# A change to a kernel

A Trainium2 kernel in Tile for eight cores. Each change is traced through the code before it is run; then its result is given, and at the end why.

## The inputs

From the reference program:

~~~python
kernel_name = 'mk_seq_preln_d1_jaxref_r8_300691'
~~~

The reference program's inputs, by name, type and shape, before any split over the cores:

~~~text
L0_attn_x: bfloat16 [16, 256, 128]
L0_attn_W_qkv: bfloat16 [128, 384]
L0_attn_ln_gamma: bfloat16 [8]
L0_attn_ln_beta: bfloat16 [8]
L0_attn_W_proj: bfloat16 [128, 128]
L0_attn_b_proj: bfloat16 [128]
L0_ffn_Wqkv: bfloat16 [6, 128, 3072]
L0_ffn_q_scale: bfloat16 [6, 64]
L0_ffn_k_scale: bfloat16 [6, 64]
L0_ffn_Wo: bfloat16 [6, 1024, 128]
L0_ffn_ln_g: bfloat16 [6, 128]
L0_ffn_ln_b: bfloat16 [6, 128]
L0_ffn_W1: bfloat16 [6, 128, 682]
L0_ffn_b1: bfloat16 [6, 682]
L0_ffn_W2: bfloat16 [6, 341, 128]
L0_ffn_b2: bfloat16 [6, 128]
~~~

## The kernel

This version passes the check below. Parts that the changes do not touch are left out, as marked.

~~~python
# ... lines 1 to 4 stand in the diff
BF = mybir.dt.bfloat16
F32 = mybir.dt.float32
A = mybir.AluOpType
F = mybir.ActivationFunctionType
# ... lines 9 to 16 stand in the diff
def input_shard_spec():
    return {"L0_attn_x": (("core_a", "core_b", "hbm"), None, None)}
def _tables():
    half = np.arange(0, 64, 2, dtype=np.float64)
    inv_freq = 1.0 / 10000.0 ** (half / 64)
    t = np.arange(T, dtype=np.float64)
    ang = inv_freq[:, None] * t[None, :]
    base = (half + 0.4 * 64) / (1.4 * 64)
    power = (t - T // 2) / 16
    sc = base[:, None] ** power[None, :]
    c = np.cos(ang)
    tn = np.sin(ang) / c
    perm = np.arange(T).reshape(2, 4, 32).transpose(0, 2, 1).reshape(-1)
    ctab = np.stack([c * sc, (c / sc)[:, perm]], 1) * 1024.0
    ctab = np.tile(ctab, (4, 1, 1)).reshape(128, 2 * T)
    tk = tn[:, perm]
    ttab = np.tile(np.stack([tn, -tn, tk, -tk], 1), (4, 1, 1)).reshape(128, 4 * T)
    p = np.arange(128)
    ident = np.eye(128)
    bd8 = (p[:, None] // 8 == p[None, :] // 8) / 8.0
    j = np.arange(32)
    oneh = (j[None, :] % 4 == p[:, None] // 32) * 1.0
    a = np.arange(32)
    own = np.where(a[None, :] >= p[:, None] % 32, 0.0, -1e30)
    nxt = np.where(a[None, :] <= p[:, None] % 32, 0.0, -1e30)
    mask = np.concatenate([own, nxt], 1)
    hm = np.stack([((p // 8) % 4 == cc) * 1.0 for cc in range(4)], 1)
    onesc = np.stack([np.tile(((np.arange(32) // 8) == cc) * 1.0, (128, 1)) for cc in range(4)], 1).reshape(128, 128)
    parts = dict(ident=ident, hm=hm, bd8=bd8, onesc=onesc, oneh=oneh, mask=mask, ctab=ctab, ttab=ttab)
    off, o = {}, 0
    for k, v in parts.items():
        off[k] = (o, v.shape[1])
        o += v.shape[1]
    return np.concatenate([np.asarray(v, np.float32) for v in parts.values()], 1), off
# ... lines 51 to 62 stand in the diff
                 P="sqk", rb="sqq")
    TWO = ("fa", "fb", "ba", "bb", "bc", "xs", "xf", "vk")
# ... lines 65 to 97 stand in the diff
        self.vi = {}
        r = 0
        def put(name, n, src, cols=(0, 128)):
            nonlocal r
            self.vi[name] = r
            g.dma_start(out=vec[r : r + n, cols[0] : cols[1]], in_=src)
            r += n
        self.vi["qs"] = r
        for qk, key in enumerate(("L0_ffn_q_scale", "L0_ffn_k_scale")):
# ... lines 107 to 113 stand in the diff
        put("lnb", 6, ins["L0_ffn_ln_b"][:, :])
        for ag in range(2):
# ... lines 116 to 149 stand in the diff
        self.L = {}
    def setup1(self):
# ... lines 152 to 158 stand in the diff
        nv = self.nv
        ct, dt, a0 = self.tabs
# ... lines 161 to 172 stand in the diff
        for j in range(2):
            nc.vector.tensor_copy(selr[:, :, j], idv[:, :, j, 0:4].rearrange("p c r -> p r c").unsqueeze(3)
                                  .broadcast_to((128, 4, 2, 64)))
        self.c["selb"] = selb[:].rearrange("p a b c -> p (a b c)")
        self.c["selr"] = selr[:].rearrange("p a b c d -> p (a b c d)")
# ... lines 178 to 212 stand in the diff
        self.L[l] = dict(W=W, Wo=Wo, W1=W1, W2=W2)
    def prep_layer(self, l):
        nc = self.nc
# ... lines 216 to 229 stand in the diff
                nc.tensor.matmul(pb[0:k, ag * 3 + c : ag * 3 + c + 1], W1[:, ag * DI + o : ag * DI + o + k],
                                 self.vTb[:, self.vi["lnb"] + l : self.vi["lnb"] + l + 1], start=True, stop=True)
        vi = self.vi["b1_00"] + l
        bv = b1[:].rearrange("p (a c) -> p a c", a=2)
        pbv = pb[:, 0:6].rearrange("p (a c) -> p a c", a=2)
        vv = self.vT[:, vi : vi + 31 : 6].rearrange("p (a c) -> p a c", a=2)
# ... lines 236 to 258 stand in the diff
        nc.tensor.matmul(xc[:, 0:T], self.c["cen"], xb, start=True, stop=True)
        sq = self.w(b, "lnsq", [T])
        self.act(sq[:], xc[:, 0:T], F.Square)
        va = self.ps()
        nc.tensor.matmul(va[:, 0:T], self.c["ones"], sq[:], start=True, stop=True)
# ... lines 264 to 269 stand in the diff
        else:
            nc.vector.scalar_tensor_tensor(out, xc[:, 0:T], g, rs[:], A.mult, A.mult)
    def attn0(self, b):
        nc, c = self.nc, self.c
        px = self.ps(dt=BF, shape=(128, 1024))
        for t in range(2):
            nc.tensor.transpose(px[:, 128 * t : 128 * t + 128], self.xin[:, 2 * b + t, :], c["ident"])
        xT = self.w(b, "xT", [T], F32)
        nc.vector.tensor_copy(xT[:], px[:, 0:T])
        xb = self.w(b, "xb", [T])
        nc.vector.tensor_copy(xb[:], px[:, 0:T])
        z = self.w(b, "z", [T])
        self.ln(b, xb[:], lambda xc, rs: nc.vector.tensor_tensor(z[:], xc, rs, A.mult))
        yield
        gam = self.v0[:, 0:1]
        bet = self.v0[:, 1:2]
        qn = []
        for qk in range(2):
            pq = self.ps()
            nc.tensor.matmul(pq[:, 0:T], self.W0c[:, qk].rearrange("p h d -> p (h d)"), z[:], start=True, stop=True)
            sq = self.w(b, f"q0s{qk}", [T])
            self.act(sq[:], pq[:, 0:T], F.Square)
            pv = self.ps()
            nc.tensor.matmul(pv[:, 0:T], c["bd8"], sq[:], start=True, stop=True)
            lg = self.w(b, f"q0l{qk}", [T], F32)
            self.act(lg[:], pv[:, 0:T], F.Ln, bias=1e-5)
            rs = self.w(b, f"q0r{qk}", [T], F32)
            self.act(rs[:], lg[:], F.Exp, scale=-0.5)
            q = self.w(b, f"q0n{qk}", [T])
            nc.vector.scalar_tensor_tensor(q[:], pq[:, 0:T], gam, rs[:], A.mult, A.mult)
            qn.append(q)
        q = self.w(b, "q0f", [T])
        nc.vector.tensor_scalar(q[:], qn[0][:], bet, None, A.add)
        km = self.w(b, "k0m", [4, T])
        hmf = self.hmf
        for cc in range(4):
            nc.vector.tensor_scalar(km[:, cc], qn[1][:], bet, hmf[:, cc : cc + 1], A.add, A.mult)
        Vm = self.Vm[b]
        for w2 in range(2):
            pv = self.ps()
            nc.tensor.matmul(pv[:, 0:128], z[:, 128 * w2 : 128 * w2 + 128], self.W0[:, 256:384], start=True, stop=True)
            for cc in range(4):
                nc.scalar.activation(
                    Vm[:, w2, cc].rearrange("p (R k) -> p R k", R=4)[:, :, 8 * cc : 8 * cc + 8],
                    pv[:, 0:128].rearrange("p (R k) -> p R k", R=4)[:, :, 8 * cc : 8 * cc + 8], F.Copy)
        yield
        P = self.w(b, "P", [4, 4, 2, 64])
        for Rp in range(2):
            S = [self.ps("so") for _ in range(2)]
            for cc in range(4):
                for w2 in range(2):
                    for u in range(2):
                        for Ri in range(2):
                            R = 2 * Rp + Ri
                            t0 = 128 * w2 + 64 * u
                            nc.tensor.matmul(S[Ri][64 * u : 64 * u + 64, (cc * 2 + w2) * 64 : (cc * 2 + w2) * 64 + 64],
                                             km[32 * R : 32 * R + 32, cc, t0 : t0 + 64],
                                             q[32 * R : 32 * R + 32, t0 : t0 + 64], start=True, stop=True)
            for Ri in range(2):
                self.act(P[:, 2 * Rp + Ri].rearrange("p a b c -> p (a b c)"), S[Ri][:], F.Exp)
        yield
        O = [self.ps("so") for _ in range(2)]
        for od in range(2):
            for w2 in range(2):
                for cc in range(4):
                    for R in range(4):
                        for u in range(2):
                            col = od * 128 + w2 * 64
                            lh = Vm[64 * u : 64 * u + 64, w2, cc, 32 * R : 32 * R + 32] if od == 0 else \
                                c["onesc"][64 * u : 64 * u + 64, 32 * cc : 32 * cc + 32]
                            nc.tensor.matmul(O[u][32 * R : 32 * R + 32, col : col + 64], lh,
                                             P[64 * u : 64 * u + 64, R, cc, w2, :], start=cc == 0, stop=cc == 3)
        On = self.w(b, "O0n", [2, 2, 64])
        for u in range(2):
            lg = self.w(b, f"o0l{u}", [128], F32)
            self.act(lg[:], O[u][:, 128:256], F.Ln)
            rs = self.w(b, f"o0r{u}", [128], F32)
            self.act(rs[:], lg[:], F.Exp, scale=-1.0)
            nc.vector.tensor_tensor(On[:, :, u], O[u][:, 0:128].rearrange("p (w q) -> p w q", w=2),
                                    rs[:].rearrange("p (w q) -> p w q", w=2), A.mult)
        y = self.ps()
        nc.tensor.matmul(y[:, 0:T], self.Wp0[:], On[:].rearrange("p a b c -> p (a b c)"), start=True, stop=True)
        x1 = self.w(b, "x1", [T], F32)
        bp = self.v0[:, 2:3]
        nc.vector.scalar_tensor_tensor(x1[:], y[:, 0:T], bp, xT[:], A.add, A.add)
        x1b = self.w(b, "x1b", [T])
        nc.vector.scalar_tensor_tensor(x1b[:], y[:, 0:T], bp, xT[:], A.add, A.add)
        yield
# ... lines 358 to 361 left out
        def skew(xc, rs):
            nc.vector.tensor_tensor(xf[0:64, 0:T], xc[0:64, :], rs[0:64, :], A.mult)
            nc.vector.tensor_tensor(xf[64:128, 1 : T + 1], xc[64:128, :], rs[64:128, :], A.mult)
# ... lines 365 to 368 left out
    def layer(self, b, l):
        nc, c = self.nc, self.c
        L = self.L[l]
# ... lines 372 to 374 left out
        raw = [self.w(b, "rawq", [4, 2, T]), self.w(b, "rawk", [4, 2, T])]
# ... lines 376 to 378 left out
        def rawp(qk):
            for g in range(4):
                pq = self.ps("ev")
# ... lines 382 to 387 left out
                eng = nc.vector if qk == 1 else nc.gpsimd
                r2 = raw[qk][:, g].rearrange("p h t -> p (h t)")
                eng.tensor_tensor(sq[qk][:, g].rearrange("p h t -> p (h t)"), r2, r2, A.mult)
        def rmsp(qk):
            with self.hp(200 if qk == 1 else 100):
# ... lines 393 to 400 left out
                self.act(rr[:], lg[:], F.Exp, scale=-0.5)
                for g2 in range(2):
                    pr = self.ps()
                    for gi in range(2):
                        g = 2 * g2 + gi
                        nc.tensor.matmul(pr[:, gi * T : gi * T + T], c["selb"][:, 128 * g : 128 * g + 128], rr[:],
                                         start=True, stop=True)
                    nc.vector.scalar_tensor_tensor(
                        rC[qk][:, 2 * g2 : 2 * g2 + 2], pr[:].rearrange("p (g t) -> p g t", g=2), 1e12 / 1024,
                        c["ctab"][:, qk * T : qk * T + T].unsqueeze(1).broadcast_to((128, 2, T)), A.min, A.mult)
        vq = self.w(b, "vq", [4, 2, T])
        def rotp(qk, G):
            gs = slice(2 * G, 2 * G + 2)
            u = raw[qk]
            v = vq[:, gs] if qk == 0 else self.w(b, "vk", [2, 2, T])[:]
            tt = c["ttab"][:, 2 * T * qk : 2 * T * qk + 2 * T].rearrange("p (h t) -> p h t", h=2)
            if qk == 0 and G == 1:
                for g in (2, 3):
                    nc.gpsimd.tensor_tensor(u[:, g], raw[qk][:, g], rC[qk][:, g].unsqueeze(1).broadcast_to((128, 2, T)), A.mult)
                    nc.gpsimd.tensor_tensor(vq[:, g, ::-1], u[:, g], tt, A.mult)
                return
            nc.vector.tensor_tensor(u[:, gs], raw[qk][:, gs], rC[qk][:, gs].unsqueeze(2).broadcast_to((128, 2, 2, T)), A.mult)
            nc.vector.tensor_tensor(v[:, :, ::-1], u[:, gs], tt.unsqueeze(1).broadcast_to((128, 2, 2, T)), A.mult)
            if qk == 1:
                nc.vector.tensor_tensor(kr[:, gs], u[:, gs], v, A.add)
                for r in range(4):
                    nc.sync.dma_start(
                        out=self.kbd[b][32 * r : 32 * r + 32, gs, :, :, r].rearrange("p g h w t -> p (g h w) t"),
                        in_=kr[32 * r : 32 * r + 32, gs].rearrange("p g h (w t) -> p (g h w) t", w=2))
        rawp(1)
        yield
        rawp(0)
        yield
        rmsp(1)
        yield
        V = self.w(b, "V", [8, 4, 64])
        Wv = L["W"][:, 2048:3072].rearrange("p (g r d) -> p r g d", g=4, r=4)
        for w2 in range(4):
            pv = self.ps("ev")
            for wi in range(2):
                w = 2 * w2 + wi
                for r in range(4):
                    nc.tensor.matmul(pv[32 * r : 32 * r + 32, wi * 256 : wi * 256 + 256].rearrange("p (g d) -> p g d", g=4),
                                     xs[:, 32 * w : 32 * w + 32], Wv[:, r], start=True, stop=True)
            self.act(V[:, 2 * w2 : 2 * w2 + 2].rearrange("p w g d -> p (w g d)"), pv[:], F.Copy)
        rotp(1, 0)
        yield
        rotp(1, 1)
        rmsp(0)
        yield
        rotp(0, 0)
        yield
        rotp(0, 1)
        yield
# ... lines 455 to 460 stand in the diff
                for h in range(2):
                    for q in (raw[0], vq):
                        nc.tensor.matmul(S[:, 64 * w : 64 * w + n],
                                         self.kbd[b][:, g, h, w // 4].rearrange("p r (a w) -> p (r a) w", w=4)[:, :, w % 4],
                                         q[:, g, h, 32 * w : 32 * w + n], start=False,
                                         stop=(w == 7 and h == 1 and q is vq), skip_group_check=True)
            self.act(P[:, g].rearrange("p w t -> p (w t)"), S[:], F.Exp, scale=8.0)
            if g == 1:
                yield
        dn = self.ps()
# ... lines 471 to 476 left out
        rec = self.w(b, "rec", [T])
        with self.hp():
            self.act(lg[:], dn[:, 0:T], F.Ln)
            self.act(rec[:], lg[:], F.Exp, scale=-1.0)
        yield
        rb = self.w(b, "rb", [4, 2, T])
        for r in range(4):
            pr = self.ps("ev")
            for j in range(2):
                nc.tensor.matmul(pr[:, j * T : j * T + T], c["selr"][:, 128 * (2 * r + j) : 128 * (2 * r + j) + 128],
                                 rec[:], start=True, stop=True)
            self.act(rb[:, r], pr[:].rearrange("p (j t) -> p j t", j=2), F.Copy)
        On = self.On[b]
        for rp in range(2):
            O = [self.ps("so") for _ in range(2)]
            for j in range(2):
                for w in range(8):
                    n = 64 if w < 7 else 32
                    for ri in range(2):
                        for cc in range(2):
                            g, r = 2 * cc + j, 2 * rp + ri
                            nc.tensor.matmul(O[ri][64 * cc : 64 * cc + 64, j * T + 32 * w : j * T + 32 * w + n],
                                             V[32 * r : 32 * r + 32, w, g, :], P[32 * r : 32 * r + 32, g, w, 0:n],
                                             start=w == 0, stop=w == 7, skip_group_check=True)
            for ri in range(2):
                r = 2 * rp + ri
                nc.vector.tensor_tensor(On[:, r, :, 1 : T + 1], O[ri][:].rearrange("p (j t) -> p j t", j=2), rb[:, r], A.mult)
        yield
        y = self.ps()
        WoV = L["Wo"][:].rearrange("p r j n -> p (r j) n")
        for r in range(4):
            for j in range(2):
                for hf in range(2):
                    nc.tensor.matmul(y[64 * hf : 64 * hf + 64, 0 : T + 1], WoV[:, j * 4 + r, 64 * hf : 64 * hf + 64],
                                     On[:, r, j, 1 - hf : 258 - hf], start=(r == 0 and j == 0), stop=(r == 3 and j == 1))
        xs2 = self.w(b, "xs", [T + 1])
        xa = self.w(b, "xa", [T + 1], F32)
        with self.hp():
            nc.vector.tensor_tensor(xs2[:], y[:, 0 : T + 1], self.xf[b][:], A.add)
        nc.vector.tensor_tensor(xa[:], y[:, 0 : T + 1], self.xf[b][:], A.add)
        xn = self.w(b, "xn", [T])
        with self.hp():
            self.ln(b, xs2[:, 0:T], xn[:], self.vT[:, self.vi["lng"] + l : self.vi["lng"] + l + 1])
        yield
        ge = self.w(b, "ge", [3, T])
        hh = self.hh[b]
        pf = []
        with self.hp():
            for ci, (o, k) in enumerate(CH):
# ... lines 526 to 540 stand in the diff
                for hf in range(2):
                    nc.tensor.matmul(y2[64 * hf : 64 * hf + 64, 0 : T + 1], L["W2"][0:k2, ci, 64 * hf : 64 * hf + 64],
                                     hh[0:k2, ci, 1 - hf : 258 - hf], start=ci == 0, stop=ci == 2)
            xsn = self.w(b, "xs", [T + 1])
            nc.vector.tensor_tensor(xsn[:], y2[:, 0 : T + 1], xa[:], A.add)
        xf = self.w(b, "xf", [T + 1], F32)
        nc.vector.tensor_tensor(xf[:], y2[:, 0 : T + 1], xa[:], A.add)
        self.xf[b], self.xs[b] = xf, xsn
        yield
    def fin(self, b):
        nc = self.nc
        xo = self.w(b, "xo", [T])
        xf, x1 = self.xf[b], self.x1[b]
        nc.vector.tensor_tensor(xo[0:64, :], xf[0:64, 0:T], x1[0:64, :], A.add)
        nc.vector.tensor_tensor(xo[64:128, :], xf[64:128, 1 : T + 1], x1[64:128, :], A.add)
        for t in range(2):
            pt = self.ps(dt=BF, shape=(128, 1024))
            nc.tensor.transpose(pt[:, 0:128], xo[:, t::2], self.c["ident"])
            nc.vector.tensor_copy(self.mine[:, b, t], pt[:, 0:128])
        yield
    def stream(self, b):
        at = self.attn0(b)
        with self.hp(400 if b == 0 else 0):
            next(at)
        if b == 0:
            self.setup1()
        yield
        with self.hp(400 if b == 0 else 0):
            next(at)
        yield
        if b == 0:
            self.setup2()
            self.load_layer(0)
            with self.hp(400):
                next(at)
            yield
            self.setup3()
            with self.hp(400):
                next(at)
# ... lines 580 to 596 stand in the diff
    def run(self):
# ... lines 598 to 625 stand in the diff
                              in_=every.rearrange("p r (b f) -> p r b f", b=2))
def kernel(tc: tile.TileContext, ins: dict, outs: list) -> None:
    K(tc, ins, outs).run()
~~~

## The check

Each version is built for the chip and then run in the instruction-level simulator with its race detector on. The run must end, and the outputs must be finite and agree with the reference within bounds. A version can fail by a data race, a semaphore race, a deadlock, NaN or inf, wrong values, a read of memory that it has not written, or a refusal by the build. The simulator fills memory that was never written with NaN and refuses most reads of bytes that still belong to an earlier tile. Tile gives a tile its slot at its first write; tiles of one tag take their slots in the order in which the code first writes them, while other ready work may be reordered; a deadlock over slots is found when the kernel is built. The race detector takes semaphore waits and drains, with what follows from them, as order. Queue order serves between TensorE's matmuls and transposes, except in the row-tile case below; on another engine it does not order a compute instruction's write after an earlier compute instruction's read, whatever the distance. It also counts as data races, when nothing orders them, two engines on one PSUM bank and 32-partition quadrant, reads included; two matmuls from different row tiles of one tiling mode into one bank and quadrant; and two Pool instructions in which different Q7 cores both read or both write the same 16 partitions, the cores being counted from each operand's start partition. A wait on an engine's compute instruction covers its earlier compute instructions. Most reads of SBUF or PSUM bytes last written under another tensor's name are refused, padding included.

## Change 1, to the kernel above

~~~diff
--- before.py
+++ after.py
@@ -1,4 +1,4 @@
-import math
+from contextlib import nullcontext
 import numpy as np
 import concourse.tile as tile
 from concourse import mybir
@@ -9,8 +9,8 @@
 LNEXP = "natural_log_exp_and_others"
 GELU = "gelu_and_others"
 DEPTH = 6
-OFFSET = 1
-PAUSE = 6
+BIAS = 18.0
+PSUM = {"ev": 2, "so": 3, "ms": 3}
 T = 256
 DI = 341
 CH = ((0, 128), (128, 128), (256, 85))
@@ -51,12 +51,324 @@
 def _npbf(x):
     import ml_dtypes
     return x.astype(ml_dtypes.bfloat16)
+LN_FUNCS = (F.Ln, F.Exp)
+BW = {"SP": 0.05, "ACT": 0.05, "POOL": 0.5}
+def _side(t):
+    out, cur = [], None
+    for tok in t.replace("(", " ( ").replace(")", " ) ").split():
+        if tok == "(":
+            cur = []
+        elif tok == ")":
+            out.append(cur)
+            cur = None
+        elif cur is not None:
+            cur.append(tok)
+        else:
+            out.append([tok])
+    return out
+def _rearrange(arr, pat, **sizes):
+    lhs, rhs = (_side(t) for t in pat.split("->"))
+    dims = []
+    for grp, n in zip(lhs, arr.shape):
+        known = 1
+        for x in grp:
+            known *= sizes.get(x, 1)
+        for x in grp:
+            if x not in sizes:
+                sizes[x] = n // known
+        dims += grp
+    arr = arr.reshape([sizes[x] for x in dims])
+    order = [x for grp in rhs for x in grp]
+    arr = arr.transpose([dims.index(x) for x in order])
+    return arr.reshape([int(np.prod([sizes[x] for x in grp])) for grp in rhs])
+class View:
+    def __init__(self, tile_, arr, ops):
+        self.tile, self.arr, self.ops = tile_, arr, ops
+    @property
+    def shape(self):
+        return self.arr.shape
+    def __getitem__(self, i):
+        return View(self.tile, self.arr[i], self.ops + [lambda v: v[i]])
+    def rearrange(self, p, **k):
+        return View(self.tile, _rearrange(self.arr, p, **k), self.ops + [lambda v: v.rearrange(p, **k)])
+    def unsqueeze(self, i):
+        return View(self.tile, np.expand_dims(self.arr, i), self.ops + [lambda v: v.unsqueeze(i)])
+    def broadcast_to(self, sh):
+        return View(self.tile, np.broadcast_to(self.arr, sh), self.ops + [lambda v: v.broadcast_to(sh)])
+    def bitcast(self, dt):
+        return View(self.tile, self.arr[:, ::2], self.ops + [lambda v: v.bitcast(dt)])
+    def real(self):
+        v = self.tile.get()
+        for f in self.ops:
+            v = f(v)
+        return v
+class Lazy:
+    def __init__(self, make, shape, dtype, name):
+        self.make, self.shape, self.dtype, self.name, self.t = make, list(shape), dtype, name, None
+        self.arr = np.arange(int(np.prod(shape)), dtype=np.int32).reshape(self.shape)
+        self.row = int(np.prod(self.shape[1:]))
+    def __getitem__(self, i):
+        return View(self, self.arr[i], [lambda v: v[i]])
+    def get(self):
+        if self.t is None:
+            self.t = self.make()
+        return self.t
+class Op:
+    __slots__ = ("eng", "fn", "dur", "preds", "succs", "npred", "ready", "prio", "start", "end", "tab", "mark", "bias",
+                 "alloc", "mode", "dma", "idx", "tiles")
+class Rec:
+    def __init__(self, nc):
+        self.nc = nc
+        self.ops, self.acc = [], {}
+        self.psum, self.rot, self.tag_of = {}, {}, {}
+        self.mark, self.bias = None, 0.0
+        for name, eng in (("vector", "DVE"), ("scalar", "ACT"), ("tensor", "PE"), ("gpsimd", "POOL"), ("sync", "SP")):
+            setattr(self, name, Eng(self, eng, getattr(nc, name)))
+    def tile(self, t, tag, bufs, psum):
+        name = t.name
+        if psum:
+            self.psum[name] = tag
+        else:
+            self.rot.setdefault((tag, bufs), []).append(name)
+    @staticmethod
+    def region(v):
+        a = v.arr
+        f = a[0] % v.tile.row
+        return v.tile.name, int(a.flat[0]) // v.tile.row, int(a[-1].flat[0]) // v.tile.row + 1, int(f.min()), int(f.max()) + 1
+    def add(self, eng, obj, m, a, k):
+        aps = [x for x in list(a) + list(k.values()) if isinstance(x, View)]
+        out = k["out"] if "out" in k else a[0]
+        op = Op()
+        op.idx, op.eng, op.mark, op.bias = len(self.ops), eng, self.mark, self.bias
+        self.mark = None
+        real = lambda x: x.real() if isinstance(x, View) else x
+        op.fn = lambda: getattr(obj, m)(*[real(x) for x in a], **{n: real(x) for n, x in k.items()})
+        op.preds, op.succs, op.tiles = {}, [], set()
+        op.tab = op.alloc = op.mode = op.dma = None
+        free = int(np.prod(out.shape[1:]))
+        isps = lambda x: x.tile.name in self.psum
+        anyps = any(isps(x) for x in aps)
+        if m == "dma_start":
+            op.dur = BW[eng]
+            n = int(np.prod(out.shape)) * 2
+            op.dma = n / 180e3 if "kbd" in out.tile.name else n / 330e3
+        elif eng == "PE":
+            kk, mm = a[1].shape[0], a[1].shape[-1]
+            q = lambda v: 32 if v <= 32 else 64 if v <= 64 else 128
+            op.mode = (q(kk), q(mm))
+            op.dur = max(0.026, free / 2400 + 0.003)
+        elif eng == "ACT":
+            op.dur = (0.051 if isps(a[1]) else 0.092) + free / 1200
+            if any(isinstance(k.get(x), View) for x in ("bias", "scale")):
+                op.dur += 0.093
+            f = a[2]
+            op.tab = "G" if f == F.Gelu else "L" if f in LN_FUNCS else None
+        elif eng == "DVE":
+            bf = all(x.tile.dtype == BF for x in aps) and not anyps
+            sp = 1.0
+            if bf and m == "tensor_tensor":
+                sp = 2.0
+            elif bf and m in ("tensor_copy", "tensor_scalar", "memset"):
+                sp = 4.0
+            elif m == "reciprocal":
+                sp = 0.125
+            op.dur = 0.065 + free / 960 / sp
+        else:
+            op.dur = 0.03 + free / 1200 if m == "memset" else 0.09 + 2 * free / 1000
+        for x in aps:
+            wr = x is out
+            name, p0, p1, f0, f1 = self.region(x)
+            op.tiles.add(name)
+            lst = self.acc.setdefault(name, [])
+            for (q0, q1, g0, g1, o, w) in lst:
+                if (wr or w) and o is not op and p0 < q1 and q0 < p1 and f0 < g1 and g0 < f1:
+                    self.edge(o, op, raw=w)
+            lst.append((p0, p1, f0, f1, op, wr))
+            if name in self.psum and len(lst) == 1:
+                op.alloc = name
+        self.ops.append(op)
+        return op
+    def edge(self, a, b, raw=True):
+        if a.dma is not None:
+            lat = ("d", 0)
+        elif a.eng == b.eng:
+            lat = 0.0 if a.eng == "PE" or not raw else 0.13
+        else:
+            lat = 0.18
+        cur = b.preds.get(a.idx)
+        if cur is None or (isinstance(cur, float) and (isinstance(lat, tuple) or lat > cur)):
+            b.preds[a.idx] = lat
+    def schedule(self):
+        ops = self.ops
+        for (tag, bufs), names in self.rot.items():
+            for i in range(bufs, len(names)):
+                prev = self.acc.get(names[i - bufs], [])
+                nxt = self.acc.get(names[i], [])
+                if not nxt:
+                    continue
+                for x in prev:
+                    for y in nxt:
+                        if x[4] is not y[4] and (y[5] or y is nxt[0]):
+                            self.edge(x[4], y[4], raw=False)
+        for o, nx in zip(ops, ops[1:]):
+            o.succs = []
+            if o.mark == "mask":
+                for p, lat in nx.preds.items():
+                    if p != o.idx:
+                        o.preds.setdefault(p, lat)
+        ops[-1].succs = []
+        for o in ops:
+            o.npred = len(o.preds)
+            for p, lat in o.preds.items():
+                ops[p].succs.append((o, lat))
+        full = lambda o, lat: (2.3 + o.dma) if isinstance(lat, tuple) else lat
+        indeg = [o.npred for o in ops]
+        order = [o for o in ops if o.npred == 0]
+        for o in order:
+            for s2, _ in o.succs:
+                indeg[s2.idx] -= 1
+                if indeg[s2.idx] == 0:
+                    order.append(s2)
+        assert len(order) == len(ops)
+        for o in reversed(order):
+            o.prio = o.dur + max([full(o, lat) + s2.prio for s2, lat in o.succs], default=0.0)
+        for o in ops:
+            o.prio += o.bias
+            o.ready = 0.0
+        left = {}
+        for o in ops:
+            for t in o.tiles:
+                if t in self.psum:
+                    left[t] = left.get(t, 0) + 1
+        slots = {tag: [0.0] * n for tag, n in PSUM.items()}
+        tend = {}
+        avail = {e: [] for e in ("DVE", "ACT", "PE", "POOL", "SP")}
+        free = {e: 0.0 for e in avail}
+        for o in ops:
+            if o.npred == 0:
+                avail[o.eng].append(o)
+        rem = [o.npred for o in ops]
+        table, gleft, dmafree = "L", 0, 1.0
+        lastmode = None
+        out = []
+        n = 0
+        INF = 1e18
+        while n < len(ops):
+            best = None
+            for e, lst in avail.items():
+                t_e, cand = INF, None
+                for o in lst:
+                    r = o.ready
+                    if o.alloc is not None:
+                        sl = slots[self.psum[o.alloc]]
+                        r = max(r, min(sl)) if sl else INF
+                    if o.tab is not None and table == "G" and o.tab == "L":
+                        r = INF
+                    if table == "G" and o.alloc is not None and o.mark != "pf" and self.psum[o.alloc] == "so":
+                        r = INF
+                    if o.tab == "G" and table == "L":
+                        r = max(r, free[e]) + 1.28
+                    r = max(r, free[e])
+                    if r < t_e - 0.03 or (cand is not None and r < t_e + 0.03 and o.prio > cand.prio):
+                        t_e, cand = min(r, t_e) if cand is not None and r >= t_e else r, o
+                if cand is not None and (best is None or t_e < best[0]):
+                    best = (t_e, e)
+            assert best is not None and best[0] < INF, "no runnable op"
+            t_e, e = best
+            cand, cr = None, 0
+            for o in avail[e]:
+                r = o.ready
+                if o.alloc is not None:
+                    sl = slots[self.psum[o.alloc]]
+                    r = max(r, min(sl)) if sl else INF
+                if o.tab == "L" and table == "G":
+                    r = INF
+                if table == "G" and o.alloc is not None and o.mark != "pf" and self.psum[o.alloc] == "so":
+                    r = INF
+                if r <= t_e + 0.03 and (cand is None or o.prio > cand.prio) and not (o.tab == "G" and table == "L" and False):
+                    cand, cr = o, r
+            if cand is None:
+                for o in avail[e]:
+                    if o.tab == "G" and table == "L":
+                        cand, cr = o, o.ready
+            o = cand
+            avail[e].remove(o)
+            start = max(free[e], cr)
+            if o.tab == "G" and table == "L":
+                out.append((start, len(out), "G"))
+                start = max(start, free[e]) + 1.28
+                table, gleft = "G", 3
+            d = o.dur
+            if e == "PE":
+                if lastmode is not None and lastmode != o.mode:
+                    d += 0.1
+                lastmode = o.mode
+            o.start, o.end = start, start + d
+            out.append((start, len(out), o))
+            if o.tab == "G":
+                gleft -= 1
+                if gleft == 0:
+                    out.append((o.end, len(out), "L"))
+                    table = "L"
+                    o_end2 = o.end + 1.28
+                else:
+                    o_end2 = o.end
+            elif o.mark == "pregelu" and slots["so"]:
+                out.append((o.end, len(out), "G"))
+                table, gleft = "G", 3
+                o_end2 = o.end + 1.28
+            else:
+                o_end2 = o.end
+            free[e] = o_end2
+            n += 1
+            done = o.end
+            if o.dma is not None:
+                st = max(o.end + 1.3, dmafree)
+                dmafree = st + o.dma
+                done = dmafree + 0.9
+            if o.alloc is not None:
+                sl = slots[self.psum[o.alloc]]
+                sl.remove(min(sl))
+            for t in o.tiles:
+                if t in self.psum:
+                    left[t] -= 1
+                    tend[t] = max(tend.get(t, 0.0), done)
+                    if left[t] == 0:
+                        slots[self.psum[t]].append(tend[t] + 0.18)
+            for s2, lat in o.succs:
+                s2.ready = max(s2.ready, done + (0.0 if isinstance(lat, tuple) else lat))
+                rem[s2.idx] -= 1
+                if rem[s2.idx] == 0:
+                    avail[s2.eng].append(s2)
+        out.sort(key=lambda x: (x[0], x[1]))
+        return [x[2] for x in out], max(o.end for o in ops)
+    def emit(self, tc):
+        order, est = self.schedule()
+        self.est = est
+        with tc.manual_schedule():
+            self.nc.scalar.preload_act_table_set(LNEXP)
+            for o in order:
+                if o == "G":
+                    self.nc.scalar.preload_act_table_set(GELU)
+                elif o == "L":
+                    self.nc.scalar.preload_act_table_set(LNEXP)
+                else:
+                    o.fn()
+class Eng:
+    def __init__(self, rec, eng, obj):
+        self._r, self._e, self._o = rec, eng, obj
+    def __getattr__(self, m):
+        return lambda *a, **k: self._r.add(self._e, self._o, m, a, k)
 class K:
     def __init__(self, tc, ins, outs):
-        self.tc, self.nc, self.ins, self.outs = tc, tc.nc, ins, outs
+        self.tc, self.ins, self.outs = tc, ins, outs
+        self.nc = Rec(tc.nc)
     def ps(self, tag="ms", shape=(128, 512), dt=F32):
         self.n = getattr(self, "n", 0) + 1
-        return self.pp.tile(list(shape), dt, name=f"ps{self.n}", tag=tag, bufs=2 if tag == "ev" else 3)
+        nm = f"ps{self.n}"
+        t = Lazy(lambda: self.pp.tile(list(shape), dt, name=nm, tag=tag, bufs=PSUM[tag]), shape, dt, nm)
+        self.nc.tile(t, tag, PSUM[tag], True)
+        return t
     SHARE = dict(q0l0="fa", q0l1="fa", q0r0="fb", q0r1="fb", lnlg="fa", lnrs="fb", lk="fa", lq="fa", dlg="fa",
                  o0l0="fa", o0l1="fa", o0r0="fb", o0r1="fb", lnsq="ba", q0s0="ba", q0s1="ba", q0n0="bb", q0n1="bb",
                  xb="bc", z="bd", x1b="bc", q0f="bd2", xn="bc", O0n="bd", xo="bc", xn0="fb",
@@ -65,33 +377,42 @@
     def w(self, b, name, shape, dt=BF):
         self.n = getattr(self, "n", 0) + 1
         tag = self.SHARE.get(name, name)
-        return self.wp.tile([128] + list(shape), dt, name=f"{name}_{b}_{self.n}", tag=f"{tag}_{b}",
-                            bufs=2 if tag in self.TWO else 1)
-    def hp(self, n=200):
-        return self.tc.high_priority(offset=n)
+        bufs = 2 if tag in self.TWO else 1
+        sh, nm = [128] + list(shape), f"{name}_{b}_{self.n}"
+        t = Lazy(lambda: self.wp.tile(sh, dt, name=nm, tag=f"{tag}_{b}", bufs=bufs), sh, dt, nm)
+        self.nc.tile(t, f"{tag}_{b}", bufs, False)
+        return t
+    def lt(self, shape, dt, name, tag):
+        t = Lazy(lambda: self.lp.tile(list(shape), dt, name=name, tag=tag), shape, dt, name)
+        self.nc.tile(t, "lp" + tag, 2, False)
+        return t
+    def tile(self, shape, dt, name):
+        return Lazy(lambda: self.cp.tile(list(shape), dt, name=name), shape, dt, name)
+    def hp(self, n=0):
+        return nullcontext()
     def setup(self):
         nc, ins = self.nc, self.ins
         cp = self.cp
         tab, off = _tables()
-        dt = nc.inline_tensor(_npbf(tab), name="ctables")
+        dt = nc.nc.inline_tensor(_npbf(tab), name="ctables")
         x = ins["L0_attn_x"]
         g = nc.gpsimd
-        self.xin = cp.tile([128, 4, 128], BF, name="xin")
-        vec0 = cp.tile([32, 128], BF, name="vec0")
-        vec = cp.tile([96, 128], BF, name="vec")
+        self.xin = self.tile([128, 4, 128], BF, name="xin")
+        vec0 = self.tile([32, 128], BF, name="vec0")
+        vec = self.tile([96, 128], BF, name="vec")
         nc.vector.memset(vec0[:], 0.0)
         nc.vector.memset(vec[:], 0.0)
         nc.sync.dma_start(out=self.xin[:], in_=x[:, :, :].rearrange("b (t p) c -> p (b t) c", p=128))
-        ct = cp.tile([128, tab.shape[1]], BF, name="ct")
+        ct = self.tile([128, tab.shape[1]], BF, name="ct")
         a0 = off["oneh"][0]
         nc.scalar.dma_start(out=ct[:, 0:a0], in_=dt[:, 0:a0])
-        self.W0 = cp.tile([128, 384], BF, name="W0")
+        self.W0 = self.tile([128, 384], BF, name="W0")
         nc.sync.dma_start(out=self.W0[:], in_=ins["L0_attn_W_qkv"][:, :])
         for r, key in enumerate(("L0_attn_ln_gamma", "L0_attn_ln_beta")):
             nc.scalar.dma_start(out=vec0[r : r + 1, :].rearrange("o (h d) -> o h d", d=8),
                                 in_=ins[key][:].unsqueeze(0).unsqueeze(0).broadcast_to((1, 16, 8)))
         nc.scalar.dma_start(out=vec0[2:3, :], in_=ins["L0_attn_b_proj"][:].unsqueeze(0))
-        self.Wp0 = cp.tile([128, 128], BF, name="Wp0")
+        self.Wp0 = self.tile([128, 128], BF, name="Wp0")
         nc.sync.dma_start(out=self.Wp0[:], in_=ins["L0_attn_W_proj"][:, :])
         self.c = {k: ct[:, o : o + n] for k, (o, n) in off.items()}
         self.tabs = (ct, dt, a0)
@@ -107,7 +428,7 @@
             g.dma_start(out=vec[r : r + 12, :].rearrange("a (q p) -> a q p", q=4),
                         in_=ins[key][:, :].rearrange("l (h p) -> (l h) p", h=2).unsqueeze(1).broadcast_to((12, 4, 32)))
             r += 12
-        qsb = cp.tile([128, 2, 6, 64], BF, name="qsb")
+        qsb = self.tile([128, 2, 6, 64], BF, name="qsb")
         for qk, key in enumerate(("L0_ffn_q_scale", "L0_ffn_k_scale")):
             g.dma_start(out=qsb[:, qk], in_=ins[key][:, :].unsqueeze(0).broadcast_to((128, 6, 64)))
         put("lng", 6, ins["L0_ffn_ln_g"][:, :])
@@ -116,34 +437,34 @@
             for c, (o, n) in enumerate(CH):
                 put(f"b1_{ag}{c}", 6, ins["L0_ffn_b1"][:, ag * DI + o : ag * DI + o + n], (0, n))
         self.vec, self.nv, self.qraw, self.vec0 = vec, r, qsb, vec0
-        cen = cp.tile([128, 128], BF, name="cen")
-        ones = cp.tile([128, 128], BF, name="ones")
+        cen = self.tile([128, 128], BF, name="cen")
+        ones = self.tile([128, 128], BF, name="ones")
         nc.vector.memset(ones[:], 1.0 / 128)
         nc.vector.tensor_scalar(cen[:], self.c["ident"], 1.0 / 128, None, A.subtract)
         self.c["cen"], self.c["ones"], self.c["seld"] = cen[:], ones[:], self.c["oneh"]
-        W0c = cp.tile([128, 2, 16, 8], BF, name="W0c")
+        W0c = self.tile([128, 2, 16, 8], BF, name="W0c")
         self.W0c = W0c
         src = self.W0[:, 0:256].rearrange("p (h d) -> p h d", d=8)
-        s0 = cp.tile([128, 32], F32, name="s0")
+        s0 = self.tile([128, 32], F32, name="s0")
         nc.vector.tensor_reduce(s0[:], src, axis=mybir.AxisListType.X, op=A.add)
         nc.vector.tensor_scalar(s0[:], s0[:], 0.125, None, A.mult)
         nc.vector.tensor_tensor(W0c[:].rearrange("p a h d -> p (a h) d"), src,
                                 s0[:].unsqueeze(2).broadcast_to((128, 32, 8)), A.subtract)
-        self.hmf = cp.tile([128, 4], F32, name="hmf")
+        self.hmf = self.tile([128, 4], F32, name="hmf")
         nc.vector.tensor_copy(self.hmf[:], self.c["hm"])
         self.kbd, self.Vm, self.On, self.hh, self.acc = [], [], [], [], []
         for b in range(2):
-            vm = cp.tile([128, 2, 4, 128], BF, name=f"Vm{b}")
+            vm = self.tile([128, 2, 4, 128], BF, name=f"Vm{b}")
             g.memset(vm[:].rearrange("p a b c -> p (a b c)").bitcast(F32), 0.0)
             self.Vm.append(vm)
         for b in range(2):
-            kb = cp.tile([128, 4, 2, 2, 4, 128], BF, name=f"kbd{b}")
+            kb = self.tile([128, 4, 2, 2, 4, 128], BF, name=f"kbd{b}")
             g.memset(kb[:].rearrange("p a b c d e -> p (a b c d e)").bitcast(F32), 0.0)
             self.kbd.append(kb)
-            on = cp.tile([128, 4, 2, 258], BF, name=f"On{b}")
+            on = self.tile([128, 4, 2, 258], BF, name=f"On{b}")
             g.memset(on[:, :, :, ::257], 0.0)
             self.On.append(on)
-            hh = cp.tile([128, 3, 258], BF, name=f"hh{b}")
+            hh = self.tile([128, 3, 258], BF, name=f"hh{b}")
             g.memset(hh[:, :, ::257], 0.0)
             g.memset(hh[64:96, 2, 1:257], 1.0)
             self.hh.append(hh)
@@ -152,7 +473,7 @@
         nc, cp = self.nc, self.cp
         pv = self.ps()
         nc.tensor.matmul(pv[:, 0:32], self.vec0[:], self.c["ident"][0:32, 0:32], start=True, stop=True)
-        self.v0 = cp.tile([128, 4], F32, name="v0")
+        self.v0 = self.tile([128, 4], F32, name="v0")
         nc.vector.tensor_copy(self.v0[:], pv[:, 0:4])
     def setup2(self):
         nc, cp = self.nc, self.cp
@@ -161,12 +482,12 @@
         nc.sync.dma_start(out=ct[:, a0:], in_=dt[:, a0:])
         pv = self.ps()
         nc.tensor.matmul(pv[:, 0:nv], self.vec[0:nv, :], self.c["ident"][0:nv, 0:nv], start=True, stop=True)
-        self.vT = cp.tile([128, nv], F32, name="vT")
+        self.vT = self.tile([128, nv], F32, name="vT")
         nc.vector.tensor_copy(self.vT[:], pv[:, 0:nv])
-        self.vTb = cp.tile([128, nv], BF, name="vTb")
+        self.vTb = self.tile([128, nv], BF, name="vTb")
         nc.vector.tensor_copy(self.vTb[:], pv[:, 0:nv])
-        selb = cp.tile([128, 4, 4, 32], BF, name="selb")
-        selr = cp.tile([128, 4, 2, 2, 64], BF, name="selr")
+        selb = self.tile([128, 4, 4, 32], BF, name="selb")
+        selr = self.tile([128, 4, 2, 2, 64], BF, name="selr")
         idv = self.c["ident"].rearrange("p (c j x) -> p c j x", c=2, j=2)
         nc.vector.tensor_copy(selb[:], self.c["ident"].rearrange("p (g x) -> p g x", g=4)[:, :, 0:4].unsqueeze(3)
                               .broadcast_to((128, 4, 4, 32)))
@@ -178,35 +499,35 @@
     def setup3(self):
         nc, cp = self.nc, self.cp
         q0 = self.vi["qs"]
-        qv = cp.tile([128, 24], F32, name="qv")
-        t1 = cp.tile([128, 24], F32, name="t1")
+        qv = self.tile([128, 24], F32, name="qv")
+        t1 = self.tile([128, 24], F32, name="t1")
         nc.vector.tensor_tensor(t1[:], self.vT[:, q0 : q0 + 24], self.vT[:, q0 : q0 + 24], A.mult)
         nc.vector.tensor_scalar(t1[:], t1[:], 1e-24, 2e-12, A.is_lt, A.mult)
         nc.vector.tensor_tensor(qv[:], self.vT[:, q0 : q0 + 24], t1[:], A.add)
         nc.vector.scalar_tensor_tensor(qv[:], qv[:], 2.0**-20, qv[:], A.mult, A.mult)
-        inv = cp.tile([128, 24], F32, name="inv")
+        inv = self.tile([128, 24], F32, name="inv")
         nc.vector.reciprocal(inv[:], qv[:])
-        self.wsel = cp.tile([128, 24, 32], BF, name="wsel")
+        self.wsel = self.tile([128, 24, 32], BF, name="wsel")
         nc.vector.tensor_tensor(self.wsel[:], self.c["oneh"].unsqueeze(1).broadcast_to((128, 24, 32)),
                                 inv[:].unsqueeze(2).broadcast_to((128, 24, 32)), A.mult)
-        t2 = cp.tile([128, 768], F32, name="t2")
+        t2 = self.tile([128, 768], F32, name="t2")
         qf = self.qraw[:].rearrange("p a b c -> p (a b c)")
         nc.vector.tensor_tensor(t2[:], qf, qf, A.mult)
         nc.vector.tensor_scalar(t2[:], t2[:], 1e-24, 2e-12, A.is_lt, A.mult)
-        self.qsb = cp.tile([128, 2, 6, 2, 32], BF, name="qsbc")
+        self.qsb = self.tile([128, 2, 6, 2, 32], BF, name="qsbc")
         nc.vector.tensor_tensor(self.qsb[:].rearrange("p a b c d -> p (a b c d)"), qf, t2[:], A.add)
     def load_layer(self, l):
         nc, ins = self.nc, self.ins
         n = lambda s: f"{s}{l}"
-        W = self.lp.tile([128, 3072], BF, name=n("W"), tag="W")
+        W = self.lt([128, 3072], BF, n("W"), "W")
         nc.sync.dma_start(out=W[:], in_=ins["L0_ffn_Wqkv"][l, :, :])
-        Wo = self.lp.tile([128, 4, 2, 128], BF, name=n("Wo"), tag="Wo")
+        Wo = self.lt([128, 4, 2, 128], BF, n("Wo"), "Wo")
         src = ins["L0_ffn_Wo"][l, :, :].rearrange("(c jr d) n -> c d jr n", c=2, jr=8, d=64)
         for c in range(2):
             nc.sync.dma_start(out=Wo[64 * c : 64 * c + 64].rearrange("p r j n -> p (r j) n"), in_=src[c])
-        W1 = self.lp.tile([128, 2 * DI], BF, name=n("W1"), tag="W1")
+        W1 = self.lt([128, 2 * DI], BF, n("W1"), "W1")
         nc.sync.dma_start(out=W1[:], in_=ins["L0_ffn_W1"][l, :, :])
-        W2 = self.lp.tile([128, 3, 128], BF, name=n("W2"), tag="W2")
+        W2 = self.lt([128, 3, 128], BF, n("W2"), "W2")
         nc.sync.dma_start(out=W2[:, 0:2], in_=ins["L0_ffn_W2"][l, 0:256, :].rearrange("(c p) n -> p c n", c=2))
         nc.sync.dma_start(out=W2[0:85, 2], in_=ins["L0_ffn_W2"][l, 256:341, :])
         nc.sync.dma_start(out=W2[85:86, 2], in_=ins["L0_ffn_b2"][l : l + 1, :])
@@ -216,14 +537,14 @@
         n = lambda s: f"{s}{l}"
         L = self.L[l]
         W, W1 = L["W"], L["W1"]
-        Ws = self.lp.tile([128, 2, 4, 2, 4, 32], BF, name=n("Ws"), tag="Ws")
+        Ws = self.lt([128, 2, 4, 2, 4, 32], BF, n("Ws"), "Ws")
         for qk in (1, 0):
             for h in range(2):
                 nc.gpsimd.tensor_tensor(
                     Ws[:, qk, :, h],
                     W[:, qk * 1024 : qk * 1024 + 1024].rearrange("p (g r h d) -> p g r h d", g=4, r=4, h=2)[:, :, :, h],
                     self.qsb[:, qk, l, h].unsqueeze(1).unsqueeze(1).broadcast_to((128, 4, 4, 32)), A.mult)
-        b1 = self.lp.tile([128, 6], F32, name=n("b1e"), tag="b1e")
+        b1 = self.lt([128, 6], F32, n("b1e"), "b1e")
         pb = self.ps()
         for ag in range(2):
             for c, (o, k) in enumerate(CH):
@@ -236,23 +557,8 @@
         nc.vector.tensor_tensor(bv[:, :, 0:2], pbv[:, :, 0:2], vv[:, :, 0:2], A.add)
         nc.vector.tensor_tensor(bv[0:85, :, 2], pbv[0:85, :, 2], vv[0:85, :, 2], A.add)
         L["Ws"], L["b1"] = Ws, b1
-    def dep(self, a, b):
-        self.tc.add_manual_dep(a.ins, b.ins.name,
-                               mybir.DependencyInfo(mybir.DependencyClass.NoSync, mybir.DependencyReason.DATA),
-                               reason="act table order")
     def act(self, out, in_, f, **kw):
-        i = self.nc.scalar.activation(out, in_, f, **kw)
-        if f in (F.Ln, F.Exp, F.Gelu):
-            self.dep(i, self.tab)
-            self.users.append(i)
-        return i
-    def table(self, name):
-        i = self.nc.scalar.preload_act_table_set(name)
-        for u in self.users:
-            self.dep(i, u)
-        if self.tab is not None:
-            self.dep(i, self.tab)
-        self.tab, self.users = i, []
+        return self.nc.scalar.activation(out, in_, f, **kw)
     def ln(self, b, xb, out, g=None):
         nc = self.nc
         xc = self.ps()
@@ -264,6 +570,8 @@
         lg = self.w(b, "lnlg", [T], F32)
         self.act(lg[:], va[:, 0:T], F.Ln, bias=1e-5)
         rs = self.w(b, "lnrs", [T], F32)
+        if g is not None:
+            nc.mark = "pregelu"
         self.act(rs[:], lg[:], F.Exp, scale=-0.5)
         if g is None:
             out(xc[:, 0:T], rs[:])
@@ -455,6 +763,7 @@
         P = self.w(b, "P", [4, 8, 64])
         for g in range(4):
             S = self.ps("so")
+            nc.mark = "mask"
             nc.tensor.matmul(S[:].rearrange("p (w t) -> p w t", w=8), c["ident"], c["mask"].unsqueeze(1).broadcast_to((128, 8, 64)), start=True, stop=False, skip_group_check=True)
             for w in range(8):
                 n = 64 if w < 7 else 32
@@ -526,15 +835,13 @@
                 p = self.ps("so")
                 pf.append(p)
                 for ag in (1, 0):
+                    nc.mark = "pf"
                     nc.tensor.matmul(p[0:k, ag * T : ag * T + T], L["W1"][:, ag * DI + o : ag * DI + o + k], xn[:],
                                      start=True, stop=True)
             for ci, (o, k) in enumerate(CH):
-                if ci == 0:
-                    self.table(GELU)
                 self.act(ge[0:k, ci], pf[ci][0:k, T : 2 * T], F.Gelu, bias=L["b1"][0:k, 3 + ci : 4 + ci])
                 nc.vector.scalar_tensor_tensor(hh[0:k, ci, 1 : T + 1], pf[ci][0:k, 0:T], L["b1"][0:k, ci : ci + 1],
                                                ge[0:k, ci], A.add, A.mult)
-            self.table(LNEXP)
             y2 = self.ps()
             for ci, (o, k) in enumerate(CH):
                 k2 = 86 if ci == 2 else k
@@ -580,17 +887,11 @@
             self.prep_layer(0)
             yield
         yield from at
-        if b == 1:
-            for _ in range(PAUSE):
-                yield
         for l in range(DEPTH):
             it = self.layer(b, l)
             for i, _ in enumerate(it):
-                if b == 1 and l + 1 < DEPTH and i == 1:
+                if b == 0 and l + 1 < DEPTH and i == 9:
                     self.load_layer(l + 1)
-                if b == 0 and l + 1 < DEPTH and i == 9:
-                    if l + 1 not in self.L:
-                        self.load_layer(l + 1)
                     self.prep_layer(l + 1)
                 yield
         yield from self.fin(b)
@@ -598,28 +899,19 @@
         tc, nc = self.tc, self.nc
         with tc.sbuf_pool(name="cp", bufs=1) as self.cp, tc.sbuf_pool(name="lp", bufs=2) as self.lp, \
                 tc.sbuf_pool(name="wp", bufs=1) as self.wp, tc.psum_pool(name="pp", bufs=6) as self.pp:
-            self.mine = self.cp.tile([128, 2, 2, 128], BF, name="mine")
-            self.tab, self.users = None, []
-            self.table(LNEXP)
+            self.mine = self.tile([128, 2, 2, 128], BF, name="mine")
             self.setup()
             self.x1, self.xf, self.xs = [None, None], [None, None], [None, None]
-            s = [self.stream(0), self.stream(1)]
-            done = [False, False]
-            i = 0
-            while not all(done):
-                for b in range(2):
-                    if b == 1 and i < OFFSET:
-                        continue
-                    if not done[b]:
-                        try:
-                            next(s[b])
-                        except StopIteration:
-                            done[b] = True
-                i += 1
-            every = self.kbd[0][:, 0:2].rearrange("p g h w r t -> p (g h w r t)").rearrange("p (r f) -> p r f", r=8)
+            for b in range(2):
+                nc.bias = BIAS if b == 0 else 0.0
+                for _ in self.stream(b):
+                    pass
+            nc.emit(tc)
+            nc = nc.nc
+            every = self.kbd[0][:, 0:2].real().rearrange("p g h w r t -> p (g h w r t)").rearrange("p (r f) -> p r f", r=8)
             with tc.collective(replica_groups=[list(range(8))], shared_outs=[every], sems=1) as cc:
                 (recv,) = cc.sems
-                cc.remote_dma_broadcast_einops(every, self.mine[:].rearrange("p b t c -> p (b t c)"), remote_sem=recv,
+                cc.remote_dma_broadcast_einops(every, self.mine[:].real().rearrange("p b t c -> p (b t c)"), remote_sem=recv,
                                                repeat="R p f -> S p R f")
                 cc.wait_inc(recv, 16, acquire=[every])
             nc.sync.dma_start(out=self.outs[0][:, :, :].rearrange("(r b) (p t) c -> p r b (t c)", b=2, t=2),
~~~

### Trace

1. The hunks, in order.
   - Imports and constants: `OFFSET` and `PAUSE` go; `BIAS = 18.0` and `PSUM = {"ev": 2, "so": 3, "ms": 3}` come.
   - `View`, `Lazy`, `Op`, `Rec`, `Eng`: the instructions of `setup` and of both streams are recorded, list-scheduled by a model, and emitted under `tc.manual_schedule()`.
   - `ps`, `w`, `lt`, `tile`: tiles become lazy; `hp` becomes a null context.
   - `setup` to `prep_layer`: only the allocators change.
   - `dep`, `table`: removed; table loads now come from `emit`.
   - `ln`, the mask matmul and the `p` matmuls get marks.
   - `stream`, `run`: stream 0 is recorded whole, then stream 1; the collective uses `.real()` views.

2. Banks: `ev` 2 + `so` 3 + `ms` 3 is 8 tiles of 2 KiB, all eight banks, as before. SBUF shapes are unchanged. This closes.

3. Names. Could cp tiles collide now that `self.cp.tile(...)` sits in a lambda? Each passes `name=name`. The earlier `vm`, `kb` and `on` loops kept two live tiles from one variable in a `bufs=1` pool, so slots followed names. One name does collide: cp `"W0"` and `n("W")` for layer 0. `acc["W0"]` merges them, which only adds edges from lower to higher record index (the layer-0 `W` load also waits for reads of the cp tile). No order is lost.

4. Weight rotation. `W2` of tag `lpW` may overwrite `W0` only after stream 1 has used it, yet stream 1 is recorded later. `schedule` runs after both recordings and takes `prev = self.acc.get(names[i - bufs])`, so stream 1's reads are included. `assert len(order) == len(ops)` would expose a cycle. Stream 1 of layer 0 does not read layer 2, so none arises here.

5. `bitcast` uses `self.arr[:, ::2]`, so a memset's recorded range ends one bf16 element early (for `kbd`, 0 to 4095 of 4096). Is an access to the last element alone unordered? The printed `kbd` and `Vm` accesses are strided ranges whose minimum lies well below the end, so they overlap it. This closes.

6. PSUM order in the recorder. Edges are made only under `p0 < q1 and q0 < p1 and f0 < g1 and g0 < f1`. The slot is charged to one op: `if name in self.psum and len(lst) == 1: op.alloc = name`. Does anything make a tile's other matmuls follow its first one? For the mask tile, yes: the mask matmul covers all 512 columns, so all later ones overlap it. For a tile filled by disjoint matmuls there is no edge and no `alloc`.

7. The V tiles test that. Each `pv = self.ps("ev")` gets 8 matmuls at partitions `32 * r` and columns `wi * 256`, for `wi` 0 to 1 and `r` 0 to 3: eight disjoint regions. Only the one with `wi=0, r=0` carries `alloc`. The four tiles pv0 to pv3 give 4 allocating and 28 free matmuls, all ready once `xs` and `W` are there.

8. What does the model do while `ev` is full? `rawp(1)` and `rawp(0)` ask for 8 `ev` tiles over two slots before V. An allocating op gets `r = max(r, min(sl)) if sl else INF`. A free V matmul keeps `r = o.ready`. The engine choice takes the smallest `r`, so while PE waits for an `ev` evacuation the free V matmuls are chosen whatever their priority. At 64 columns by 4 groups, one costs about 0.11 µs, and an evacuation of 512 columns takes about 0.5 µs, so several fit in every wait.

9. The emitted order is followed with two `ev` slots. PE's list holds free matmuls of pv0, pv1 and pv2 before the allocating matmuls of these tiles, since those wait for a slot in the model. `Lazy.get` makes the tile at its first emitted write, so the free matmul is the real first write. Early tiles occupy the two slots. A third first write then needs one of them released, which needs its ACT `Copy`. That `Copy` reads all eight regions, so it needs the `wi=0, r=0` matmul, which stands later in PE's order. PE stands at the third tile's write and cannot reach it. That is a cycle.

10. Could the recorder's slot count prevent it? `sl.remove(min(sl))` runs only for `o.alloc is not None`, so free matmuls are never counted. Could Tile reorder around it? The emission is inside `manual_schedule()`, whose purpose is a fixed order; its internals are not shown. Even if only each engine's own order is kept, the cycle in step 9 remains.

11. A second case needs no left-out lines. In `attn0` four `S` tiles go through three `so` slots, each with 16 disjoint matmuls. The fourth's allocating op is INF after S0, S1 and S2. Its next matmul is picked after about 33 matmuls of 0.03 µs, near 1.0 µs; the first Exp starts near 0.95 + 0.18 = 1.13 µs. So a fourth `so` tile is first written before any release is emitted. On per-engine order alone this one resolves, because S0's matmuls precede it; under strict emission order it already stalls.

12. Accumulation is also broken. In `O`, groups for `w2=0` and `w2=1` share bank and quadrant with disjoint columns, so no edge joins them. The `cc=0` matmul has the larger `prio`, by one duration, so both `start` matmuls go before either `cc=1`. The Trainium skill's PSUM page states that `first_mm` clears the bits of the whole bank on the quadrants written; the `w2=0` group's `cc=1` would then overwrite its `cc=0` sum. With `onesc`, the rows of `cc=0` would become zero, and `F.Ln` of zero gives -inf. This fault lies behind the slot fault, which needs no execution.

13. Activation tables. `pregelu` switches to G only if `slots["so"]` is non-empty, and under G only `pf` tiles may take `so`; three Gelus switch back. Gelu without its own switch is given one. For one stream this closes; two pregelu ops both missing the switch could mix six Gelus, which depends on the modelled times and is not followed.

14. Collective: `every` and `mine` are made by `.real()` from tiles already written, after `nc.emit(tc)` and inside the pools. This closes.

15. Ranking. The slot cycle over `ev` is met first, at build, since the emitted order places a tile's later matmuls ahead of the one that holds its slot. The cleared accumulation bits come after it at run time. The forecast is a deadlock over PSUM slots; the remaining doubt is how the fixed order treats slot waits.

Verdict before the run: it deadlocks (chance of passing: 14 in 100).

### Result

The version deadlocked.

~~~text
concourse.bass_interp.DeadlockException: Deadlock detected!
Tile ps32_300 (needed by I-301, InstMatmult from kernel.py::145) is waiting for a slot of tag 'so' of pool 'pp' (bufs=3); all of that tag's slots are held by ps29_286, ps30_288, ps31_297.
If the tiles on a line above must be live at the same time, raise bufs= for their tag or give some of them another tag.
Core 0, ins I-302, InstMatmult from kernel.py::145 deadlocked waiting for instruction I-301, InstMatmult from kernel.py::145 to start in instruction I-302
Core 0, ins I-303, InstMatmult from kernel.py::145 deadlocked waiting for instruction I-302, InstMatmult from kernel.py::145 to start in instruction I-303
Core 0, ins I-308, InstMatmult from kernel.py::145 deadlocked waiting for instruction I-307, InstMatmult from kernels/tile_own_0
~~~

## Trying a fix

Steps 6 and 11 found this: `ps32` wants an `so` slot while `ps29` to `ps31` hold all three. Each tile needs record order, which also cures step 12, and its `alloc` must await every matmul's inputs, so no part-filled tile keeps a slot. The message is cut.

~~~diff
--- before.py
+++ after.py
@@ -182,5 +182,6 @@
             lst = self.acc.setdefault(name, [])
             for (q0, q1, g0, g1, o, w) in lst:
-                if (wr or w) and o is not op and p0 < q1 and q0 < p1 and f0 < g1 and g0 < f1:
+                hit = name in self.psum or (p0 < q1 and q0 < p1 and f0 < g1 and g0 < f1)
+                if (wr or w) and o is not op and hit:
                     self.edge(o, op, raw=w)
             lst.append((p0, p1, f0, f1, op, wr))
@@ -211,4 +212,12 @@
                         if x[4] is not y[4] and (y[5] or y is nxt[0]):
                             self.edge(x[4], y[4], raw=False)
+        first = {o.alloc: o for o in ops if o.alloc is not None}
+        for o in ops:
+            if o.eng == "PE":
+                for t in o.tiles:
+                    if t in first:
+                        for p, lat in o.preds.items():
+                            if p < first[t].idx:
+                                first[t].preds.setdefault(p, lat)
         for o, nx in zip(ops, ops[1:]):
             o.succs = []
~~~

The counted matmul now comes first in each PSUM tile, so emitted first writes follow the model's slots, and accumulation groups in one bank stay whole. Inherited edges rise in record index, so they add no cycle. The new risk is the model itself: with three `ms` slots, `pq` and `xc` tiles of both streams may hold all three while each awaits a variance tile, ending in `no runnable op`. Faults in activation tables or Pool order may also have been hidden. Chance of passing: 66 in 100.

The patched version was refused by the build.

~~~text
AssertionError: no runnable op
~~~

### A second try, on top of the first

The run shows no slot message now: the build stops earlier, in `schedule`, whose `assert` says `no runnable op`, so the first patch is not yet tested in Tile. The message names no tag. By the code, `ms` has three slots, and `xc` in `ln` and both `pq` in `attn0` stay held until a second `ms` tile gives their `rs`. Three such holders from two streams leave none for `va` or `pv`; nothing in the allocation test `if sl` prevents it. This is the likely cycle. The same slip exists for the table: after `pregelu`, `G` bars every `Ln`, `Exp` and other `so` tile until three Gelus ran, even where these need such work. Holders must leave one slot, and a stalled `G` must return to `L`.

~~~diff
--- before.py
+++ after.py
@@ -271,5 +271,5 @@
                     if o.alloc is not None:
                         sl = slots[self.psum[o.alloc]]
-                        r = max(r, min(sl)) if sl else INF
+                        r = max(r, min(sl)) if len(sl) > (1 if o.mark == "hold" else 0) else INF
                     if o.tab is not None and table == "G" and o.tab == "L":
                         r = INF
@@ -283,4 +283,9 @@
                 if cand is not None and (best is None or t_e < best[0]):
                     best = (t_e, e)
+            if best is None and table == "G":
+                out.append((free["ACT"], len(out), "L"))
+                free["ACT"] += 1.28
+                table, gleft = "L", 0
+                continue
             assert best is not None and best[0] < INF, "no runnable op"
             t_e, e = best
@@ -290,5 +295,5 @@
                 if o.alloc is not None:
                     sl = slots[self.psum[o.alloc]]
-                    r = max(r, min(sl)) if sl else INF
+                    r = max(r, min(sl)) if len(sl) > (1 if o.mark == "hold" else 0) else INF
                 if o.tab == "L" and table == "G":
                     r = INF
@@ -572,4 +577,5 @@
         nc = self.nc
         xc = self.ps()
+        nc.mark = "hold"
         nc.tensor.matmul(xc[:, 0:T], self.c["cen"], xb, start=True, stop=True)
         sq = self.w(b, "lnsq", [T])
@@ -604,4 +610,5 @@
         for qk in range(2):
             pq = self.ps()
+            nc.mark = "hold"
             nc.tensor.matmul(pq[:, 0:T], self.W0c[:, qk].rearrange("p h d -> p (h d)"), z[:], start=True, stop=True)
             sq = self.w(b, f"q0s{qk}", [T])
~~~

At most two holders can now exist among three `ms` slots, so a variance tile always finds one. If only barred work remains under `G`, the model emits a load of `LNEXP` and goes on; a later Gelu switches again. The first patch keeps part-filled tiles from waiting on their inputs. Open risks are a cycle through left-out lines, and, once emitted, order faults in Tile or the race detector that no run has yet reached. Chance of passing: 62 in 100.

The patched version passed the check.

The run confirms that schedule and build now finish; the patched version was not run on a chip. Together the patches remove the stalls, but the first orders more than needed: disjoint writes of one PSUM tile lose freedom, and early part-filling is given up. The first try's "its `alloc` must await every matmul's inputs" asks more than `ps32` needs: by the code, an edge from the holder to the tile's other accesses suffices there. Its "so they add no cycle" does not follow either, since slot rotation also makes edges from stream 1 back to lower record indices; it is the passed `assert len(order) == len(ops)` that shows there is no cycle. Neither the `hold` limit nor the return to `L` was run alone.

## Why change 1 failed

The recorder must charge a tile's slot at the write that it emits first, because Tile gives the slot at the first write; with the charge fixed to one op, that op must come before every other access. `ps29` to `ps32` are the four `S` tiles of `attn0` in stream 0. The model can charge only three of them before an `Exp` has emptied one, so at least one of the four was first written by a matmul without `alloc`. Before the change Tile ordered the instructions itself, with no `manual_schedule()`.

The second stop lay in the model. A tile whose release needs another tile of its tag must leave a slot for that tile; `if sl` does not see to this. The `hold` limit gives that room. The return to `L` rests on a like rule, that a table may bar work only while other work can run; the runs do not tell which of the two was needed.

On a chip. The build stops while the instructions are being ordered, so no program exists and nothing reaches a chip.

The trace in hindsight. The forecast was right, and steps 6, 9 and 10 hold the mechanism, but step 15 ranks the wrong tag: "The slot cycle over `ev` is met first" is false; the message names `so`. Step 11 names the right tiles, yet "after about 33 matmuls" is false: the tile suffixes 286 to 300 span 15 numbers. "On per-engine order alone this one resolves" is false: some of the 16 matmuls of `ps29` come after I-301. Step 5 is false in "0 to 4095 of 4096": `kbd` has 8192 elements per partition, the range ending at 8191. Step 3 is false in "only adds edges from lower to higher record index": through the merged `acc["W0"]`, the rotation also makes the layer-2 `W` load wait for stream 1's reads of the cp tile, which are recorded later.

The chain I-303, I-302, I-301 shows that PE keeps its emitted order while a slot is waited for, which is all the cycle needs; it does not show whether the order across engines is fixed too. The `ev` cycle and step 12's cleared bits were never run alone; the patched version orders every write of a PSUM tile, so it lacks both. The trace did not look for a stall inside `schedule` itself, which the first try met.

To carry over. Where a hand-written scheduler counts PSUM slots on one op per tile, check that every other access of that tile depends on that op, or charge the slot at whichever write is emitted first; this matters above all for tiles filled by disjoint matmuls whose inputs become ready piece by piece. Then check that tiles held while they wait for another tile of their tag cannot take every slot.
